# A change to a kernel

A Trainium2 kernel in raw Bass. Each change is traced through the code before it is run; then its result is given, and at the end why.

## The inputs

From the reference program:

~~~python
kernel_name = 'mk_cond_resid_d2_seqx_r4_52c477'
_drawn_inputs = setup_inputs
def setup_inputs(seed: int=0):
    np.random.seed(seed)
    _w = jnp.asarray
    def _rec_inputs():
        import jax
        import jax.numpy as jnp
        _rk = jax.random.key(seed)
        x = -0.000125 + 0.9999 * jax.random.normal(jax.random.fold_in(_rk, 1), (8, 256, 1024), jnp.float32)
        _lenS = 256 - jax.random.randint(jax.random.fold_in(_rk, 7), (8,), 0, max(1, 256 // 4) + 1, jnp.int32)
        _lenS2 = 256 - jax.random.randint(jax.random.fold_in(_rk, 8), (8,), 0, max(1, 256 // 4) + 1, jnp.int32)
        itok_B_0_7 = jax.random.randint(jax.random.fold_in(_rk, 11), (8,), 0, 8, jnp.int32)
        itok_B_0_15 = jax.random.randint(jax.random.fold_in(_rk, 12), (8,), 0, 16, jnp.int32)
        return (x, itok_B_0_7, itok_B_0_15)
    x, itok_B_0_7, itok_B_0_15 = _rec_inputs()
    def _L0_cond_setup():
        import jax, jax.numpy as jnp
        import numpy as np
        TOP_K = 2
        LANG_BIAS = 5.0
        SCALING = 32.0 / 16.0
        LANGUAGE_PAD_ID = -1
        key = jax.random.key(seed)
        ks = jax.random.split(key, 6)
        B, T, D, O, E, R = (4, 512, 1024, 1024, 8, 16)
        x = jax.random.normal(ks[0], (B, T, D), dtype=jnp.float32)
        language_ids = jax.random.randint(ks[1], (B,), 0, E).astype(jnp.int64)
        W = jax.random.normal(ks[2], (O, D), dtype=jnp.float32) * (1.0 / np.sqrt(D))
        Wr = jax.random.normal(ks[3], (E, D), dtype=jnp.float32) * (1.0 / np.sqrt(D))
        A = jax.random.normal(ks[4], (E, R, D), dtype=jnp.float32) * (1.0 / np.sqrt(D))
        Bm = jax.random.normal(ks[5], (O, R), dtype=jnp.float32) * 0.0
        Bm = jnp.broadcast_to(Bm, (E, O, R)) + jax.random.normal(ks[5], (E, O, R), dtype=jnp.float32) * 0.02
        return {'x': x, 'language_ids': language_ids, 'W': W, 'Wr': Wr, 'A': A, 'B': Bm}
    _L0_cond_all = _L0_cond_setup()
    _L0_cond_in = {k: v for k, v in _L0_cond_all.items() if k in ('W', 'Wr', 'A', 'B')}
    del _L0_cond_all
    def _L1_cond_setup():
        import jax, jax.numpy as jnp
        import numpy as np
        MAX_LORAS = 16
        IN, OUT = (1024, 1024)
        B, S = (8, 512)
        key = jax.random.key(seed)
        k1, k2, k3 = jax.random.split(key, 3)
        x = jax.random.normal(k1, (B, S, IN), dtype=jnp.float32)
        adapter_ids = jax.random.randint(k2, (B,), 0, MAX_LORAS)
        weight = jax.random.normal(k3, (MAX_LORAS, OUT, IN), dtype=jnp.float32) * 0.02
        return {'x': x, 'adapter_ids': adapter_ids, 'weight': weight}
    _L1_cond_all = _L1_cond_setup()
    _L1_cond_in = {k: v for k, v in _L1_cond_all.items() if k in ('weight',)}
    del _L1_cond_all
    return {'x': x, 'itok_B_0_7': itok_B_0_7, 'itok_B_0_15': itok_B_0_15, 'L0_cond_W': _L0_cond_in['W'], 'L0_cond_Wr': _L0_cond_in['Wr'], 'L0_cond_A': _L0_cond_in['A'], 'L0_cond_B': _L0_cond_in['B'], 'L1_cond_weight': _L1_cond_in['weight']}
def setup_inputs(seed=0):
    import zlib
    import numpy as np
    out = dict(_drawn_inputs(seed))
    spreads = {}
    factors = {'L0_cond_Wr': 4.977}
    for name, (base, spread) in spreads.items():
        noise = np.random.default_rng([zlib.crc32(name.encode()), seed]).standard_normal(out[name].shape)
        drawn = base * np.exp(spread * noise) if base else spread * noise
        out[name] = jnp.asarray(drawn.astype(out[name].dtype))
    for name, factor in factors.items():
        out[name] = (out[name] * factor).astype(out[name].dtype)
    return out
~~~

## The kernel

This version passes the check below. Parts that the changes do not touch are left out, as marked.

~~~python
import concourse.bass as bass
from concourse import mybir
from contextlib import ExitStack
def cond_resid_kernel(nc, x, lang_ids, adapter_ids, w0, wr, a, b, w1, out):
    F32 = mybir.dt.float32
    F32R = mybir.dt.float32r
    I32 = mybir.dt.int32
    U32 = mybir.dt.uint32
    ALU = mybir.AluOpType
    ACT = mybir.ActivationFunctionType
    NB, T, D = x.shape
    E, R, _ = a.shape
    NA = w1.shape[0]
    P = 128
    Q = 4
    S = P // Q
    DQ = D // Q
    M = D // P
    HM = M // 2
    HALF = 512
    XT = HALF // P
    TT = T // P
    SPANS = NB * T // (2 * HALF)
    ER = E * R
    FC = ER + E
    LANG_BIAS = 5.0
    SCALING = 2.0
    GATE_STEPS = 10
    WARM = 44
    FILL = 12
    assert ER == P and M == 8 and T == 2 * P and SPANS == 2 and HALF == HM * P
    ORDER = (1, 2, 6, 7, 5, 4, 3)
    AT = {i: j for j, i in enumerate(ORDER)}
    QUARTERS = ("11", "22", "21", "12")
    ADDED = ("11", "22", "12")
    def product_end(s, i, r=HM - 1):
        first = 16 * (7 * s + AT[i])
        return first + HM * (r + 1) if s == 0 and i in (1, 2) else first + 12 + r + 1
    def k_end(s, i, k):
        return 16 * (7 * s + AT[i]) + HM * (k + 1)
    def x_item(s, h, t):
        return ("x", s, h, t)
    GROUPS = 3
    NW1 = NB * M
    L1_OUTS = NB * 2 * TT
    OUTS = 4
    KEPT = 4
    RAW = 3
    RAW1 = 5
    EARLY = 9
    EARLY_TURNS = 8
    LOADS = ([("a",)] + [x_item(0, 0, t) for t in range(XT)] + [("w", m) for m in range(HM)] +
             [x_item(0, 1, t) for t in range(XT)] + [("w", m) for m in range(HM, M)] + [("b",)] +
             [x_item(1, h, t) for h in range(2) for t in range(XT)])
    N_LOADS = len(LOADS)
    SLOT = {item: k % RAW for k, item in enumerate(LOADS)}
    for n in range(NW1):
        SLOT["w1", n] = (N_LOADS + n) % RAW if n < EARLY else (n - EARLY + RAW) % RAW1
    ALL_LOADS = LOADS + [("w1", n) for n in range(NW1)]
    TURN_AT = {item: k for k, item in enumerate(ALL_LOADS)}
    FILLS, BEFORE = {}, {}
    for s in range(RAW1):
        here = [item for item in ALL_LOADS if SLOT[item] == s]
        for k, item in enumerate(here):
            FILLS[item] = k + 1
            BEFORE[item] = here[k - 1] if k else None
    PIECES = [("xt", t) for t in range(XT)] + [("wt", r) for r in range(HM)]
    PIECES += [("x", 0, 6, t) for t in range(XT)] + [("u", 6, r) for r in range(HM)]
    PIECES += [("u", 7, r) for r in range(HM)] + [("x", 0, 7, k) for k in range(HM)] + [("b",)]
    for i in (5, 4, 3):
        PIECES += [("bd",)] if i == 4 else []
        PIECES += [("u", i, r) for r in range(HM)] + [("x", 0, i, k) for k in range(HM)]
    for i in ORDER:
        PIECES += [("x", 1, i, k) for k in range(HM)]
    PIECE_AT = {p: k for k, p in enumerate(PIECES)}
    RING = 8
    UNITS = []
    for s in range(SPANS):
        for i in ORDER:
            if s == 0 and i in (1, 2):
                continue
            for k in range(HM):
                UNITS += [(s, i, k, low) for low in range(2 if i in (1, 2, 6) else 1)]
    UNIT_AT = {u: n for n, u in enumerate(UNITS)}
    x_rows = x.rearrange("n t d -> (n t) d")
    out_rows = out.rearrange("n t d -> (n t) d")
    a_rows = a.rearrange("e r d -> (e r) d")
    w1_rows = w1.rearrange("n o i -> (n o) i")
    b_pairs = b.rearrange("(c e) (s k) r -> c s e (k r)", c=Q, s=S)
    x1_kept = nc.dram_tensor("x1_kept", [NB, P, M, T], F32, kind="Internal").ap()
    ctx = ExitStack()
    with ctx:
        def sb(name, shape, dt=F32):
            return ctx.enter_context(nc.sbuf_tensor(name, shape, dt))
        def sem(name):
            return ctx.enter_context(nc.semaphore(name))
        OP = HM * HALF
        W_SHAPE, X_SHAPE, RING_SHAPE = [P, 10 * OP], [P, M, D], [P, RING, HALF]
        with nc.sbuf_tensor("weights_f32", W_SHAPE, F32) as weights_f, \
                nc.sbuf_tensor("turned_w_f32", X_SHAPE, F32) as turned_wf, \
                nc.sbuf_tensor("tokens_f32", X_SHAPE, F32) as tokens_f, \
                nc.sbuf_tensor("ring_f32", RING_SHAPE, F32) as ring_f:
            pass
        weights, turned_w = sb("weights", W_SHAPE, F32R), sb("turned_w", X_SHAPE, F32R)
        tokens, ring = sb("tokens", X_SHAPE, F32R), sb("ring", RING_SHAPE, F32R)
        sums13 = sb("sums13", [P, HM, HALF])
        sums2 = sb("sums2", [P, HM, HALF])
        bT_hi, bT_lo = sb("bT_hi", [ER, D], F32R), sb("bT_lo", [ER, D], F32R)
        bd_hi, bd_lo = sb("bd_hi", [ER, HALF], F32R), sb("bd_lo", [ER, HALF], F32R)
        gT_hi, gT_lo = sb("gT_hi", [ER, 2, HALF], F32R), sb("gT_lo", [ER, 2, HALF], F32R)
        fac = sb("fac", [P, M, ER + S])
        raw = sb("raw", [P, RAW, D])
        stage = sb("stage", [P, 2, D])
        ident = sb("ident", [P, P])
# ... lines 115 to 120 left out
        GT = 2 * XT
# ... lines 122 to 130 left out
        banks = ctx.enter_context(nc.psum_tensor("banks", [P, 8, HALF], F32))
        PLACES = ("1h", "1l", "2h", "2l", "6l", "4h", "7h", "5h", "6h", "3h")
        def op_at(name):
            return PLACES.index(name) * OP
        def u_whole(i, low):
            at = op_at(f"{i}{'hl'[low]}")
            return weights[:, at:at + OP].rearrange("p (r f) -> p r f", r=HM)
        def quarter_w(i, r, of=turned_wf):
            return of[:, r + (HM if i in (4, 5) else 0), (HALF if i in (3, 4) else 0):][:, 0:HALF]
        def u_part(i, r, low):
            if low and i in (7, 5, 4, 3):
                return quarter_w(i, r, turned_w)
            return u_whole(i, low)[:, r]
# ... lines 144 to 147 left out
        def s2_sum(r):
            return sums2[:, r]
        t2_early = weights_f[:, op_at("4h"):op_at("4h") + OP].rearrange("p (m f) -> p m f", m=HM)
        def quarter_x(h, m, of=tokens_f):
            return of[:, h * XT:(h + 1) * XT, m * P:(m + 1) * P]
        def half_x(h, t, last):
            return tokens_f[:, h * XT + t, last * HALF:(last + 1) * HALF]
        def own_place(i, k, of):
            h, m = {7: (1, k), 5: (0, k), 4: (0, HM + k), 3: (1, HM + k)}[i]
            return quarter_x(h, m, of)
        def unit(s, i, k, low, of=ring):
            return of[:, UNIT_AT[s, i, k, low] % RING].rearrange("p (t f) -> p t f", t=XT)
        def x_part(s, i, k, low):
            if s == 0 and i in (1, 2):
                return (early_lo if low else early_hi)[:, (HM if i == 2 else 0) + k].rearrange("p (t f) -> p t f", t=XT)
            if low and i in (7, 5, 4, 3):
                return own_place(i, k, tokens)
            return unit(s, i, k, low)
        assert [UNIT_AT[0, 6, k, low] for k in range(HM) for low in range(2)] == list(range(RING))
        def t2_by_tile(t, low):
            return ring[:, low::2, t * P:(t + 1) * P]
        def sides(p):
            kind = p[0]
            if kind == "xt":
                t = p[1]
                cut = slice(t * P, (t + 1) * P)
                return (tokens_f[:, t].rearrange("p (m f) -> p m f", m=M), early_hi[:, :, cut], early_lo[:, :, cut])
            if kind == "wt":
                r = p[1]
                pairs = weights[:, 0:4 * OP].rearrange("p (i l r f) -> p i l r f", i=2, l=2, r=HM)
# ... lines 178 to 182 left out
            if kind == "u":
                _, i, r = p
                return s2_sum(r) if i == 6 else quarter_w(i, r), u_part(i, r, 0), u_part(i, r, 1)
            _, s, i, k = p
            if (s, i) == (0, 6):
                return t2_early[:, :, k * P:(k + 1) * P], t2_by_tile(k, 0), t2_by_tile(k, 1)
            if i in (1, 2):
                return quarter_x(0, (HM if i == 2 else 0) + k), unit(s, i, k, 0), unit(s, i, k, 1)
            src = unit(s, i, k, 1, ring_f) if i == 6 else own_place(i, k, tokens_f)
            return src, x_part(s, i, k, 0), x_part(s, i, k, 1)
        def main_bank(s, r):
            return banks[:, (4 * s + r) % 8, :]
        def side_bank(s, r):
            return banks[:, (4 * s + 4 + r) % 8, :]
        def feature_bank(s, h, t):
            return (0 if s else 4) + 2 * h + t // 2
        def features_of(s, h):
            at = feature_bank(s, h, 0)
            return banks[:, at:at + 2, 0:2 * FC]
        def gT_ps(s):
            at = 0 if s else 4
            return banks[:, at:at + 2, :]
        def kept_slot(e):
            return stage[:].rearrange("p a (b f) -> p (a b) f", b=2)[:, e % KEPT]
        wr_raw = sums2[:, 0, 0:2 * P]
        spare = stage[:].rearrange("p s f -> p (s f)")
        h_all = spare[:, 0:GT * FC].rearrange("p (j f) -> p j f", j=GT)
        def scratch(k):
            at = GT * FC + k * GT * E
            return spare[:, at:at + GT * E].rearrange("p (j e) -> p j e", j=GT)
        logits, top, hot1, hot2, gates = (scratch(k) for k in range(5))
        raw_loaded = [sem(f"raw_loaded{s}") for s in range(RAW1)]
        wr_loaded = sem("wr_loaded")
        lang_loaded = sem("lang_loaded")
        adapters_loaded = sem("adapters_loaded")
        wr_zeroed = sem("wr_zeroed")
        consts = sem("consts")
        ones_added = sem("ones_added")
        transposed = sem("transposed")
        fac_done = sem("fac_done")
        setup = sem("setup")
        t1_done = sem("t1_done")
        t2_done = sem("t2_done")
        t3_done = sem("t3_done")
        t4_done = sem("t4_done")
        s1_done = sem("s1_done")
        s2_done = sem("s2_done")
        s3_done = sem("s3_done")
        s4_done = sem("s4_done")
        bd_summed = sem("bd_summed")
        hi_done = sem("hi_done")
        lo_done = sem("lo_done")
        steps = sem("steps")
        featured = sem("featured")
        h_copied = sem("h_copied")
        gate_steps = sem("gate_steps")
# ... lines 239 to 260 left out
        def quarter_at(s, quarter, r):
            return 16 * s + HM * QUARTERS.index(quarter) + r
        def added_at(s, quarter, r):
            return 12 * s + HM * ADDED.index(quarter) + r
        def featured_at(s, h, t):
            return GT * s + XT * h + t
        def w1_part(g, low):
            if g % GROUPS == 2:
                return turned_w[:, HM * low:HM * (low + 1)].rearrange("p s (m f) -> p (s m) f", m=2)
            at = 4 * OP * (g % GROUPS) + 2 * OP * low
            return weights[:, at:at + 2 * OP].rearrange("p (m f) -> p m f", m=M)
        def w1_dest(n, low):
            return w1_part(n // HM, low)[:, :, (n % HM) * P:(n % HM + 1) * P]
        W1_TURNS = 4
        TURN_SLOT = [n % 2 if n < EARLY_TURNS else (n - EARLY_TURNS + 2) % W1_TURNS for n in range(NW1)]
        TURN_BEFORE = [max((k for k in range(n) if TURN_SLOT[k] == TURN_SLOT[n]), default=None) for n in range(NW1)]
        def w1_turn(n):
            at = 8 * OP + TURN_SLOT[n] * D
            return weights_f[:, at:at + D]
        def x1_place(row, low, of=tokens):
            at = (row % 2) * XT + (0 if low else 2)
            return of[:, at:at + 2]
        def x1_landed(row):
            if row == 0:
                return x1_place(row, 1, tokens_f)
            if row == 1:
                return turned_wf[:, HM:HM + 2]
            return stage[:] if row % 2 == 0 else sums2[:].rearrange("p (s a) f -> p s (a f)", s=2)
        def x1_part(row, low):
            return x1_place(row, low).rearrange("p s (m f) -> p (s m) f", m=HM)
        def raw_tile(slot):
            return raw[:, slot] if slot < RAW else ring_f[:, 2 * (slot - RAW):2 * (slot - RAW) + 2]\
                .rearrange("p s f -> p (s f)")
        def l1_bank(o):
            return banks[:, (o + 4) % 8, :]
        block = ctx.enter_context(nc.Block())
        @block.sync
        def _(sp):
            def fill(item, rows):
                s = SLOT[item]
                for c in range(Q):
                    sp.dma_start(raw_tile(s)[c * S:(c + 1) * S, :].rearrange("p (q j) -> p q j", q=Q),
                                 rows[:, :, c * DQ:(c + 1) * DQ]).then_inc(raw_loaded[s], 16)
            def load(item):
                if BEFORE[item]:
                    sp.wait_ge(transposed, TURN_AT[BEFORE[item]] + 1)
                if item[0] == "b":
                    for c in range(Q):
                        sp.dma_start(raw_tile(SLOT[item])[c * S:(c + 1) * S, :].rearrange("p (e f) -> p e f", e=E // Q),
                                     b_pairs[c]).then_inc(raw_loaded[SLOT[item]], 16)
                elif item[0] == "a":
                    fill(item, a_rows[:, :].rearrange("(q s) d -> s q d", s=S))
                elif item[0] == "x":
                    t0 = item[1] * 2 * HALF + item[2] * HALF + item[3] * P
                    fill(item, x_rows[t0:t0 + P, :].rearrange("(q s) d -> s q d", s=S))
                else:
                    fill(item, w0.rearrange("(q m s) d -> m s q d", m=M, s=S)[item[1]])
            def load_w1(n):
                item = ("w1", n)
                if BEFORE[item]:
                    sp.wait_ge(transposed, TURN_AT[BEFORE[item]] + 1)
                else:
                    sp.wait_ge(steps, product_end(1, 3))
                fill(item, w1_rows[bass.ds(ids[n // M] * D, D), :].rearrange("(q m s) d -> m s q d", m=M, s=S)[n % M])
            for item in LOADS:
                load(item)
            sp.wait_ge(adapters_loaded, 16)
            ids = [sp.value_load(adapters[0:1, r:r + 1], min_val=0, max_val=NA - 1) for r in range(NB)]
            for n in range(NW1):
                load_w1(n)
        @block.gpsimd
        def _(pool):
            nc.gpsimd.memset(wr_raw, 0.0).then_inc(wr_zeroed, 1)
            nc.gpsimd.memset(ident[:], 0.0).then_inc(consts, 1)
            nc.gpsimd.iota(iota_i[:], [[1, E]], base=0, channel_multiplier=0).then_inc(consts, 1)
            pool.wait_ge(consts, 1)
            nc.gpsimd.affine_select(out=ident[:], in_=ident[:], compare_op=ALU.not_equal, fill=1.0, base=0,
                                    pattern=[[-1, P]], channel_multiplier=1).then_inc(consts, 1)
            pool.wait_ge(consts, 3)
            def add_ones(item):
                m = item[1] % M
                spot = raw_tile(SLOT[item]).rearrange("p (q j) -> p q j", q=Q)[:, :, m * S:(m + 1) * S]
                pool.wait_ge(raw_loaded[SLOT[item]], FILLS[item] * (Q * 16))
                nc.gpsimd.tensor_tensor(spot, spot, ident[:].rearrange("p (q j) -> p q j", q=Q), ALU.add)\
                    .then_inc(ones_added, 1)
            def make_t1(t):
                pool.wait_ge(transposed, TURN_AT[x_item(0, 1, t)] + 1)
                pool.wait_ge(featured, featured_at(0, 0, t) + 1)
                if t == 0:
                    pool.wait_ge(lo_done, PIECE_AT["wt", HM - 1] + 1)
                else:
                    pool.wait_ge(t2_done, t)
                nc.gpsimd.tensor_tensor(half_x(0, t, 0), half_x(1, t, 0), half_x(0, t, 0), ALU.subtract)\
                    .then_inc(t1_done, 1)
            for m in range(HM):
                add_ones(("w", m))
            make_t1(0)
            make_t1(1)
            make_t1(2)
            add_ones(("w", HM))
            make_t1(3)
            for r in range(1, HM):
                add_ones(("w", HM + r))
            def make_s1(r):
                pool.wait_ge(gate_steps, GATE_STEPS)
                a21, a22 = quarter_w(5, r), quarter_w(4, r)
                nc.gpsimd.tensor_tensor(a21, a21, a22, ALU.add).then_inc(s1_done, 1)
            for r in range(HM):
                make_s1(r)
            for n in range(NW1):
                add_ones(("w1", n))
        @block.vector
        def _(dve):
            def turn(item):
                src = raw_tile(SLOT[item])
                if item[0] == "w":
                    dve.wait_ge(ones_added, item[1] + 1)
                    dst = turned_wf[:, item[1]]
                else:
                    dve.wait_ge(raw_loaded[SLOT[item]], FILLS[item] * (Q * 16))
                if item[0] == "b":
                    dve.wait_ge(steps, product_end(0, 2))
                    nc.vector.transpose(b_turned.rearrange("p (m q k) -> p k q m", m=M, q=Q),
                                        src.rearrange("p (e k r) -> p k e r", e=E // Q, r=R)).then_inc(transposed, 1)
                    return
                if item[0] == "a":
                    nc.vector.transpose(fac[:, :, 0:ER].rearrange("p m (q s) -> p q m s", q=Q),
                                        src.rearrange("p (q m j) -> p q m j", q=Q, m=M)).then_inc(transposed, 1)
                    return
                if item[0] == "x":
                    if item[1] == 1:
                        dve.wait_ge(steps, product_end(0, 3 if item[2] else 4))
                    dst = tokens_f[:, item[2] * XT + item[3]]
                nc.vector.transpose(dst.rearrange("p (m q s) -> p q m s", m=M, q=Q),
                                    src.rearrange("p (q m j) -> p q m j", q=Q, m=M)).then_inc(transposed, 1)
            def low(p):
                dve.wait_ge(hi_done, PIECE_AT[p] + 1)
                if p[0] == "u" and p[1] == 4:
                    dve.wait_ge(s1_done, p[2] + 1)
                if p[0] == "u" and p[1] == 7:
                    dve.wait_ge(s2_done, p[2] + 1)
                if p[0] == "x" and p[2] == 3:
                    dve.wait_ge(t3_done, (p[1] + 1) * XT)
                _, high_part, low_part = sides(p)
                nc.vector.tensor_tensor(low_part, sides(p)[0], high_part.bitcast(F32), ALU.subtract).then_inc(lo_done, 1)
            def lows(kind, *which):
                for r in range(HM):
                    low((kind, *which, r))
            def make_t1(s, t):
                dve.wait_ge(transposed, TURN_AT[x_item(s, 1, t)] + 1)
                dve.wait_ge(featured, featured_at(s, 0, t) + 1)
                dve.wait_ge(lo_done, PIECE_AT[("x", 1, 1, HM - 1) if s else ("xt", t)] + 1)
                nc.vector.tensor_tensor(half_x(0, t, 0), half_x(1, t, 0), half_x(0, t, 0), ALU.subtract)\
                    .then_inc(t1_done, 1)
            def make_t2(s, k):
                if s == 0:
                    dve.wait_ge(t1_done, k + 1)
                    dst, b22, t1 = t2_early[:, :, k * P:(k + 1) * P], half_x(1, k, 1), half_x(0, k, 0)
                    b22, t1 = (v.rearrange("p (m f) -> p m f", m=HM) for v in (b22, t1))
                else:
                    dve.wait_ge(t1_done, 2 * XT)
                    dve.wait_ge(steps, k_end(*UNITS[UNIT_AT[1, 6, k, 1] - RING][0:3]))
                    dst, b22, t1 = unit(1, 6, k, 1, ring_f), quarter_x(1, HM + k), quarter_x(0, k)
                nc.vector.tensor_tensor(dst, b22, t1, ALU.subtract).then_inc(t2_done, 1)
            def make_t3(s, t):
                dve.wait_ge(featured, featured_at(s, 1, t) + 1)
                dve.wait_ge(t1_done, s * XT + t + 1)
                nc.vector.tensor_tensor(half_x(1, t, 0), half_x(1, t, 1), half_x(1, t, 0), ALU.subtract)\
                    .then_inc(t3_done, 1)
            def make_t4(s, k):
                dve.wait_ge(t2_done, s * HM + k + 1)
                if s == 0:
                    b21 = half_x(0, k, 1).rearrange("p (m f) -> p m f", m=HM)
                    t2 = t2_early[:, :, k * P:(k + 1) * P]
                else:
                    b21, t2 = quarter_x(0, HM + k), unit(1, 6, k, 1, ring_f)
                nc.vector.tensor_tensor(b21, b21, t2, ALU.subtract).then_inc(t4_done, 1)
            def sum_bd():
                nc.vector.tensor_tensor(bd_sum, b_turned[:, 0:HALF], b_turned[:, HALF:D], ALU.subtract)\
                    .then_inc(bd_summed, 1)
            def make_s4(r):
                dve.wait_ge(s2_done, r + 1)
                a12 = quarter_w(3, r)
                nc.vector.tensor_tensor(a12, a12, s2_sum(r), ALU.subtract).then_inc(s4_done, 1)
            def make_s3(r):
                dve.wait_ge(transposed, TURN_AT["w", HM + r] + 1)
                dve.wait_ge(lo_done, PIECE_AT["wt", r] + 1)
                a11, a21 = quarter_w(7, r), quarter_w(5, r)
                nc.vector.tensor_tensor(a11, a11, a21, ALU.subtract).then_inc(s3_done, 1)
            def make_s2(r):
                dve.wait_ge(s3_done, r + 1)
                nc.vector.tensor_tensor(s2_sum(r), quarter_w(4, r), quarter_w(7, r), ALU.subtract).then_inc(s2_done, 1)
            def make_gates(s):
                at = lambda step: s * GATE_STEPS + step
# ... lines 455 to 465 left out
                dve.wait_ge(gate_steps, at(2))
                nc.vector.tensor_tensor(drop[:], top[:, :, 1], largest[:], ALU.subtract).then_inc(drop_ready, 1)
                for j in range(GT):
                    last_index = nc.vector.max_index(top_i[:, j, :], top[:, j, :], logits[:, j, :])
# ... lines 470 to 494 left out
            def gT_low(s):
                dve.wait_ge(gT_hi_done, s + 1)
                nc.vector.tensor_tensor(gT_lo[:], gT_ps(s), gT_hi[:].bitcast(F32), ALU.subtract).then_inc(gT_done, 1)
            def add_p1(s, r):
                dve.wait_ge(steps, product_end(s, 2, r))
                dve.wait_ge(p1_copied, HM * s + r + 1)
                nc.vector.tensor_tensor(sums13[:, r], side_bank(s, r), sums13[:, r], ALU.add).then_inc(p1_added, 1)
            def add_up(s, quarter, r):
                dve.wait_ge(lora_done, quarter_at(s, quarter, r) + 1)
                if quarter == "11":
                    dve.wait_ge(p1_added, HM * s + r + 1)
                elif quarter == "22":
                    dve.wait_ge(u3_copied, HM * s + r + 1)
                else:
# ... lines 509 to 514 left out
            def x1_low(row):
                for j in range(2):
                    dve.wait_ge(x1_hi_done, 2 * row + j + 1)
                    nc.vector.tensor_tensor(x1_place(row, 1)[:, j], x1_landed(row)[:, j],
                                            x1_place(row, 0)[:, j].bitcast(F32), ALU.subtract).then_inc(x1_ready, 1)
            def turn_w1(n):
                item = ("w1", n)
                dve.wait_ge(ones_added, M + n + 1)
                if TURN_BEFORE[n] is not None:
                    dve.wait_ge(w1_ready, TURN_BEFORE[n] + 1)
                else:
                    dve.wait_ge(steps, product_end(1, 6 if TURN_SLOT[n] < 2 else 3))
                nc.vector.transpose(w1_turn(n).rearrange("p (m q s) -> p q m s", m=M, q=Q),
                                    raw_tile(SLOT[item]).rearrange("p (q m j) -> p q m j", q=Q, m=M))\
                    .then_inc(transposed, 1)
            def low_w1(n):
                dve.wait_ge(w1_hi_done, n + 1)
                nc.vector.tensor_tensor(w1_dest(n, 1), w1_turn(n).rearrange("p (m f) -> p m f", m=M),
                                        w1_dest(n, 0).bitcast(F32), ALU.subtract).then_inc(w1_ready, 1)
            turn(("a",))
            turn(x_item(0, 0, 0))
            dve.wait_ge(wr_loaded, Q * 16)
            nc.vector.transpose(fac[:, :, ER:ER + S], wr_raw.rearrange("p (m j) -> p m j", m=M)).then_inc(fac_done, 1)
            turn(x_item(0, 0, 1))
            low(("xt", 0))
            dve.wait_ge(consts, 3)
            nc.vector.tensor_copy(iota_f[:], iota_i[:]).then_inc(setup, 1)
            dve.wait_ge(lang_loaded, 16)
            nc.vector.tensor_copy(lang_f[:], lang_i[:]).then_inc(setup, 1)
            turn(x_item(0, 0, 2))
            dve.wait_ge(setup, 2)
            nc.vector.tensor_tensor(bias[:], iota_f[:].unsqueeze(1).to_broadcast([P, NB, E]),
                                    lang_f[:].unsqueeze(2).to_broadcast([P, NB, E]), ALU.is_equal).then_inc(setup, 1)
            low(("xt", 1))
            dve.wait_ge(setup, 3)
            nc.vector.tensor_scalar(bias[:], bias[:], LANG_BIAS, None, ALU.mult).then_inc(setup, 1)
            turn(x_item(0, 0, 3))
            low(("xt", 2))
            turn(("w", 0))
            low(("xt", 3))
            turn(("w", 1))
            low(("wt", 0))
            turn(("w", 2))
            low(("wt", 1))
            turn(("w", 3))
            low(("wt", 2))
            turn(x_item(0, 1, 0))
            low(("wt", 3))
            turn(x_item(0, 1, 1))
            make_t2(0, 0)
            turn(x_item(0, 1, 2))
            low(("x", 0, 6, 0))
            make_t2(0, 1)
            turn(x_item(0, 1, 3))
            low(("x", 0, 6, 1))
            make_t2(0, 2)
            turn(("w", 4))
            low(("x", 0, 6, 2))
            make_t2(0, 3)
            make_s3(0)
            make_s2(0)
            turn(("w", 5))
            low(("x", 0, 6, 3))
            make_s3(1)
            make_s2(1)
            low(("u", 6, 0))
            turn(("w", 6))
            make_s3(2)
            make_s2(2)
            low(("u", 6, 1))
            turn(("w", 7))
            make_s3(3)
            make_s2(3)
            low(("u", 6, 2))
            for t in range(XT):
                make_t3(0, t)
                if t == 0:
                    low(("u", 6, 3))
            lows("u", 7)
            for r in range(HM):
                make_s4(r)
            lows("x", 0, 7)
            dve.wait_ge(setup, 4)
            make_gates(0)
            add_p1(0, 0)
            add_p1(0, 1)
            turn(("b",))
            add_p1(0, 2)
            add_p1(0, 3)
            low(("b",))
            gT_low(0)
            def span(s):
                if s == 0:
                    lows("u", 5)
                low(("x", s, 5, 0))
# ... lines 610 to 638 left out
                if s == 0:
                    for t in range(XT):
                        turn(x_item(1, 0, t))
                else:
                    low_w1(4)
# ... lines 644 to 650 left out
            low(("x", 1, 1, 1))
            turn(x_item(1, 1, 0))
            for r in range(HM):
                add_up(0, "12", r)
            for t in range(1, XT):
                turn(x_item(1, 1, t))
            low(("x", 1, 1, 2))
            low(("x", 1, 1, 3))
# ... lines 659 to 666 left out
                make_t4(1, k)
                if k:
                    low(("x", 1, 6, k - 1))
            low(("x", 1, 6, 3))
            for r in range(HM):
                add_p1(1, r)
            lows("x", 1, 7)
            gT_low(1)
            span(1)
            x1_low(0)
            for r in range(HM):
                add_up(1, "12", r)
            x1_low(1)
            turn_w1(8)
            turn_w1(9)
            low_w1(8)
            for n in range(10, NW1):
                turn_w1(n)
                low_w1(n - 1)
                if n > M + 2 and n % M == 2:
                    x1_low(n // M)
            low_w1(NW1 - 1)
        @block.scalar
        def _(act):
            act.wait_ge(wr_zeroed, 1)
            for c in range(Q):
                act.dma_start(wr_raw[c * S:c * S + E, :], wr[:, c * DQ:(c + 1) * DQ]).then_inc(wr_loaded, 16)
            act.dma_start(lang_i[:], lang_ids.partition_broadcast(P)).then_inc(lang_loaded, 16)
            act.dma_start(adapters[:], adapter_ids.unsqueeze(0)).then_inc(adapters_loaded, 16)
            def high(p):
                kind = p[0]
                if kind == "xt":
                    act.wait_ge(transposed, TURN_AT[x_item(0, 0, p[1])] + 1)
                elif kind == "wt":
                    act.wait_ge(transposed, TURN_AT["w", p[1]] + 1)
                elif kind == "b":
                    act.wait_ge(transposed, TURN_AT["b",] + 1)
                elif kind == "bd":
                    act.wait_ge(bd_summed, 1)
                elif kind == "u":
                    _, i, r = p
                    if i == 6:
                        act.wait_ge(s2_done, r + 1)
                        act.wait_ge(steps, product_end(0, 1))
                    elif i == 7:
                        act.wait_ge(s3_done, r + 1)
                        act.wait_ge(steps, product_end(0, 1))
                    elif i == 5:
                        act.wait_ge(s1_done, r + 1)
                        act.wait_ge(steps, product_end(0, 2))
                    elif i == 4:
                        act.wait_ge(transposed, TURN_AT["w", HM + r] + 1)
                        act.wait_ge(t4_done, XT)
                    else:
                        act.wait_ge(s4_done, r + 1)
                        act.wait_ge(lo_done, PIECE_AT["bd",] + 1)
                else:
                    _, s, i, k = p
                    if i == 6:
                        act.wait_ge(t2_done, HM * s + k + 1)
                    elif i == 7:
                        act.wait_ge(t3_done, (s + 1) * XT)
                    elif i == 5:
                        act.wait_ge(t1_done, (s + 1) * XT)
                    elif i == 4:
                        act.wait_ge(t4_done, s * HM + (HM if s == 0 else k + 1))
                    else:
                        act.wait_ge(transposed, TURN_AT[x_item(s, 1 if i == 3 else 0, XT - 1)] + 1)
                    if UNIT_AT[s, i, k, 0] >= RING:
                        last = UNITS[UNIT_AT[s, i, k, 0] - RING]
                        act.wait_ge(steps, k_end(*last[0:3]))
                    if i in (1, 2):
                        last = UNITS[UNIT_AT[s, i, k, 1] - RING]
                        act.wait_ge(steps, k_end(*last[0:3]))
                nc.scalar.activation(sides(p)[1], sides(p)[0], ACT.Copy).then_inc(hi_done, 1)
            def highs(kind, *which):
                for r in range(HM):
                    high((kind, *which, r))
            def copy_h(s, h):
                act.wait_ge(featured, featured_at(s, h, XT - 1) + 1)
                if s:
                    for slot in range(KEPT):
                        act.wait_ge(kept[slot], HM * 16)
                nc.scalar.activation(h_all[:, h * XT:(h + 1) * XT, :].rearrange("p (k i) f -> p k (i f)", i=2),
                                     features_of(s, h), ACT.Copy).then_inc(h_copied, 1)
            def exponentials(s):
                act.wait_ge(drop_ready, s + 1)
                nc.scalar.activation(second[:], drop[:], ACT.Exp).then_inc(second_ready, 1)
            def gT_high(s):
                act.wait_ge(gT_turned, s + 1)
                if s:
                    act.wait_ge(lora_done, 16)
                nc.scalar.activation(gT_hi[:], gT_ps(s), ACT.Copy).then_inc(gT_hi_done, 1)
            def copy_p1(s, r):
                act.wait_ge(steps, product_end(s, 1, r))
                if s:
                    act.wait_ge(summed_up, added_at(0, "22", r) + 1)
                nc.scalar.activation(sums13[:, r], main_bank(s, r), ACT.Copy).then_inc(p1_copied, 1)
            def copy_u2(s, r):
                act.wait_ge(steps, product_end(s, 6, r))
                if s:
                    act.wait_ge(summed_up, added_at(0, "12", r) + 1)
                else:
                    act.wait_ge(s4_done, r + 1)
                    act.wait_ge(lo_done, PIECE_AT["u", 6, r] + 1)
                nc.scalar.activation(sums2[:, r], main_bank(s, r), ACT.Copy).then_inc(u2_copied, 1)
            def copy_u3(s, r):
                act.wait_ge(steps, product_end(s, 7, r))
                act.wait_ge(summed_up, added_at(s, "11", r) + 1)
                nc.scalar.activation(sums13[:, r], main_bank(s, r), ACT.Copy).then_inc(u3_copied, 1)
            def keep(s, quarter, r):
                e = quarter_at(s, quarter, r)
                m = r + (HM if quarter[0] == "2" else 0)
                row = s * (NB // 2) + (HALF // T if quarter[1] == "2" else 0)
                if quarter == "21":
                    act.wait_ge(c21_copied, HM * s + r + 1)
                else:
                    act.wait_ge(summed_up, added_at(s, quarter, r) + 1)
                act.dma_start(x1_kept[row:row + HALF // T, :, m, :].rearrange("n p t -> p n t"),
                              kept_slot(e).rearrange("p (n t) -> p n t", t=T)).then_inc(kept[e % KEPT], 16)
            def keep_all(s, quarter):
                for r in range(HM):
                    keep(s, quarter, r)
            def copy_c21(s, r):
                e = quarter_at(s, "21", r)
                act.wait_ge(lora_done, e + 1)
                act.wait_ge(kept[e % KEPT], e // KEPT * 16)
                nc.scalar.activation(kept_slot(e), main_bank(s, r), ACT.Copy).then_inc(c21_copied, 1)
            def load_x1(row):
                if row < 2:
                    act.wait_ge(steps, product_end(1, 4))
                elif row == 3:
                    act.wait_ge(summed_up, added_at(1, "12", HM - 1) + 1)
                elif row >= 4:
                    act.wait_ge(x1_ready, 2 * (row - 1))
                for slot in range(KEPT):
                    act.wait_ge(kept[slot], (HM if row in (0, 1, 3) else 2 * HM) * 16)
                act.dma_start(x1_landed(row).rearrange("p s f -> p (s f)"),
                              x1_kept[row].rearrange("p m t -> p (m t)")).then_inc(x1_loaded[row % 2], 16)
            def x1_high(row):
                act.wait_ge(x1_loaded[row % 2], (row // 2 + 1) * 16)
                if row == 1:
                    act.wait_ge(steps, product_end(1, 3))
                elif row >= 2:
                    act.wait_ge(l1_ready, (row - 1) * 2 * TT)
                for j in range(2):
                    nc.scalar.activation(x1_place(row, 0)[:, j], x1_landed(row)[:, j],
                                         ACT.Copy).then_inc(x1_hi_done, 1)
            def high_w1(n):
                g = n // HM
                act.wait_ge(transposed, TURN_AT["w1", n] + 1)
                if g < GROUPS:
                    act.wait_ge(steps, product_end(1, (2, 4, 3)[g]))
                else:
                    act.wait_ge(l1_ready, (g - GROUPS + 1) * TT)
                nc.scalar.activation(w1_dest(n, 0), w1_turn(n).rearrange("p (m f) -> p m f", m=M), ACT.Copy)\
                    .then_inc(w1_hi_done, 1)
# ... lines 824 to 927 left out
        def _(pe):
# ... lines 929 to 931 left out
            def features(s, h):
                if s == 0 and h == 0:
                    pe.wait_ge(fac_done, 1)
                for t in range(XT):
                    if s and t % 2 == 0:
                        pe.wait_ge(c21_copied, 2 * h + t // 2 + 1)
                    pe.wait_ge(transposed, TURN_AT[x_item(s, h, t)] + 1)
                    xT = tokens_f[:, h * XT + t].rearrange("p (m f) -> p m f", m=M)
                    ps = banks[:, feature_bank(s, h, t), (t % 2) * FC:(t % 2 + 1) * FC]
                    for m in range(M):
                        mm = nc.tensor.matmul(ps, xT[:, m, :], fac[:, m, 0:FC], start=m == 0, stop=m == M - 1)
                    mm.then_inc(featured, 1)
            def step(s, i, k, r, bank, first):
                ps = bank.rearrange("p (t f) -> p t f", t=XT)
                u_hi, u_lo = (u_part(i, r, low)[:, k * P:(k + 1) * P] for low in range(2))
                x_hi, x_lo = x_part(s, i, k, 0), x_part(s, i, k, 1)
                nc.tensor.matmul(ps, u_hi, x_hi, start=first and k == 0, stop=False, skip_group_check=True)
                nc.tensor.matmul(ps, u_hi, x_lo, start=False, stop=False, skip_group_check=True)
                nc.tensor.matmul(ps, u_lo, x_hi, start=False, stop=k == HM - 1, skip_group_check=True)\
                    .then_inc(steps, 1)
            def lora(s, quarter, r):
                m = r + (HM if quarter[0] == "2" else 0)
                half = 1 if quarter[1] == "2" else 0
                ps = main_bank(s, r) if quarter == "21" else side_bank(s, r)
                c = slice(m * P, (m + 1) * P)
                b_hi, b_lo = (bd_hi[:, c], bd_lo[:, c]) if quarter == "12" else (bT_hi[:, c], bT_lo[:, c])
                nc.tensor.matmul(ps, b_hi, gT_hi[:, half, :], start=quarter == "11", stop=False, skip_group_check=True)
                nc.tensor.matmul(ps, b_hi, gT_lo[:, half, :], start=False, stop=False, skip_group_check=True)
                nc.tensor.matmul(ps, b_lo, gT_hi[:, half, :], start=False, stop=True,
                                 skip_group_check=True).then_inc(lora_done, 1)
            def turn_gated(s):
                pe.wait_ge(gate_steps, (s + 1) * GATE_STEPS)
                pe.wait_ge(p1_added, HM * s + 2)
                for j in range(GT):
                    turn_g = nc.tensor.transpose(gT_ps(s)[:, j // XT, (j % XT) * P:(j % XT + 1) * P],
                                                 h_all[:, j, 0:ER], ident[:])
                turn_g.then_inc(gT_turned, 1)
            def whole_piece(s, i, k):
                pe.wait_ge(lo_done, PIECE_AT["x", s, i, HM - 1 if (s, i) == (0, 6) else k] + 1)
                if s == 0 and k == 0:
                    pe.wait_ge(lo_done, PIECE_AT["u", i, HM - 1] + 1)
            def first_products():
                for r in range(HM):
                    pe.wait_ge(lo_done, PIECE_AT["wt", r] + 1)
                    for k in range(HM):
                        step(0, 1, k, r, main_bank(0, r), True)
                features(0, 1)
                for r in range(HM):
                    pe.wait_ge(h_copied, 1 + r // 2)
                    for k in range(HM):
                        step(0, 2, k, r, side_bank(0, r), True)
            def product(s, i, wait_bank, first, bank, ks=range(HM)):
                for k in ks:
                    whole_piece(s, i, k)
                    for r in range(HM):
                        if k == 0:
                            wait_bank(r)
                        step(s, i, k, r, bank(s, r), first)
            def span(s):
# ... lines 991 to 994 left out
                pe.wait_ge(gT_done, s + 1)
                pe.wait_ge(lo_done, PIECE_AT["b",] + 1)
                for r in range(HM):
                    pe.wait_ge(p1_added, HM * s + r + 1)
# ... lines 999 to 1005 left out
                product(s, 3, lambda r: pe.wait_ge(summed_up, added_at(s, "22", r) + 1), False, side_bank)
                pe.wait_ge(lo_done, PIECE_AT["bd",] + 1)
                for r in range(HM):
                    lora(s, "12", r)
# ... lines 1010 to 1040 left out
_INS = ['x', 'itok_B_0_7', 'itok_B_0_15', 'L0_cond_W', 'L0_cond_Wr', 'L0_cond_A', 'L0_cond_B', 'L1_cond_weight']
_OUTS = [((8, 256, 1024), 'float32')]
def kernel(**inputs):
# ... lines 1044 to 1049 left out
    for name in _INS:
        a = _np.ascontiguousarray(inputs[name])
        arrays[f"in_{name}_dram"] = a
        args.append(nc.dram_tensor(f"in_{name}_dram", a.shape, _mybir.dt.from_np(a.dtype), kind="ExternalInput").ap())
    for i, (shape, dtype) in enumerate(_OUTS):
        dt = _mybir.dt.from_np(_np.dtype(dtype))
        args.append(nc.dram_tensor(f"out_{i}_dram", shape, dt, kind="ExternalOutput").ap())
# ... lines 1057 to 1061 left out
~~~

## The check

Each version is built for the chip and then run in the instruction-level simulator with its race detector on. The run must end, and the outputs must be finite and agree with the reference within bounds. A version can fail by a data race, a semaphore race, a deadlock, NaN or inf, wrong values, a read of memory that it has not written, or a refusal by the build. The simulator fills memory that was never written with NaN and refuses most reads of bytes that still belong to an earlier tile.

## Change 1, to the kernel above

~~~diff
--- before.py
+++ after.py
@@ -53,13 +53,14 @@
              [x_item(0, 1, t) for t in range(XT)] + [("w", m) for m in range(HM, M)] + [("b",)] +
              [x_item(1, h, t) for h in range(2) for t in range(XT)])
     N_LOADS = len(LOADS)
-    SLOT = {item: k % RAW for k, item in enumerate(LOADS)}
+    FRONT = 7
+    SLOT = {item: k if k < FRONT else (k - FRONT) % RAW for k, item in enumerate(LOADS)}
     for n in range(NW1):
-        SLOT["w1", n] = (N_LOADS + n) % RAW if n < EARLY else (n - EARLY + RAW) % RAW1
+        SLOT["w1", n] = (N_LOADS - FRONT + n) % RAW if n < EARLY else (n - EARLY + RAW) % RAW1
     ALL_LOADS = LOADS + [("w1", n) for n in range(NW1)]
     TURN_AT = {item: k for k, item in enumerate(ALL_LOADS)}
     FILLS, BEFORE = {}, {}
-    for s in range(RAW1):
+    for s in range(FRONT):
         here = [item for item in ALL_LOADS if SLOT[item] == s]
         for k, item in enumerate(here):
             FILLS[item] = k + 1
@@ -211,7 +212,7 @@
             at = GT * FC + k * GT * E
             return spare[:, at:at + GT * E].rearrange("p (j e) -> p j e", j=GT)
         logits, top, hot1, hot2, gates = (scratch(k) for k in range(5))
-        raw_loaded = [sem(f"raw_loaded{s}") for s in range(RAW1)]
+        raw_loaded = [sem(f"raw_loaded{s}") for s in range(FRONT)]
         wr_loaded = sem("wr_loaded")
         lang_loaded = sem("lang_loaded")
         adapters_loaded = sem("adapters_loaded")
@@ -293,14 +294,21 @@
                 .rearrange("p s f -> p (s f)")
         def l1_bank(o):
             return banks[:, (o + 4) % 8, :]
+        def fill(engine, item, rows, parts=range(Q)):
+            s = SLOT[item]
+            for c in parts:
+                engine.dma_start(raw_tile(s)[c * S:(c + 1) * S, :].rearrange("p (q j) -> p q j", q=Q),
+                                 rows[:, :, c * DQ:(c + 1) * DQ]).then_inc(raw_loaded[s], 16)
+        def rows_of(item):
+            if item[0] == "a":
+                return a_rows[:, :].rearrange("(q s) d -> s q d", s=S)
+            if item[0] == "x":
+                t0 = item[1] * 2 * HALF + item[2] * HALF + item[3] * P
+                return x_rows[t0:t0 + P, :].rearrange("(q s) d -> s q d", s=S)
+            return w0.rearrange("(q m s) d -> m s q d", m=M, s=S)[item[1]]
         block = ctx.enter_context(nc.Block())
         @block.sync
         def _(sp):
-            def fill(item, rows):
-                s = SLOT[item]
-                for c in range(Q):
-                    sp.dma_start(raw_tile(s)[c * S:(c + 1) * S, :].rearrange("p (q j) -> p q j", q=Q),
-                                 rows[:, :, c * DQ:(c + 1) * DQ]).then_inc(raw_loaded[s], 16)
             def load(item):
                 if BEFORE[item]:
                     sp.wait_ge(transposed, TURN_AT[BEFORE[item]] + 1)
@@ -308,21 +316,18 @@
                     for c in range(Q):
                         sp.dma_start(raw_tile(SLOT[item])[c * S:(c + 1) * S, :].rearrange("p (e f) -> p e f", e=E // Q),
                                      b_pairs[c]).then_inc(raw_loaded[SLOT[item]], 16)
-                elif item[0] == "a":
-                    fill(item, a_rows[:, :].rearrange("(q s) d -> s q d", s=S))
-                elif item[0] == "x":
-                    t0 = item[1] * 2 * HALF + item[2] * HALF + item[3] * P
-                    fill(item, x_rows[t0:t0 + P, :].rearrange("(q s) d -> s q d", s=S))
-                else:
-                    fill(item, w0.rearrange("(q m s) d -> m s q d", m=M, s=S)[item[1]])
+                else:
+                    fill(sp, item, rows_of(item))
             def load_w1(n):
                 item = ("w1", n)
                 if BEFORE[item]:
                     sp.wait_ge(transposed, TURN_AT[BEFORE[item]] + 1)
                 else:
                     sp.wait_ge(steps, product_end(1, 3))
-                fill(item, w1_rows[bass.ds(ids[n // M] * D, D), :].rearrange("(q m s) d -> m s q d", m=M, s=S)[n % M])
-            for item in LOADS:
+                fill(sp, item, w1_rows[bass.ds(ids[n // M] * D, D), :].rearrange("(q m s) d -> m s q d", m=M, s=S)[n % M])
+            for item in LOADS[:FRONT]:
+                fill(sp, item, rows_of(item), (0, 1))
+            for item in LOADS[FRONT:]:
                 load(item)
             sp.wait_ge(adapters_loaded, 16)
             ids = [sp.value_load(adapters[0:1, r:r + 1], min_val=0, max_val=NA - 1) for r in range(NB)]
@@ -352,6 +357,15 @@
                     pool.wait_ge(t2_done, t)
                 nc.gpsimd.tensor_tensor(half_x(0, t, 0), half_x(1, t, 0), half_x(0, t, 0), ALU.subtract)\
                     .then_inc(t1_done, 1)
+            def make_s3(r):
+                pool.wait_ge(transposed, TURN_AT["w", HM + r] + 1)
+                pool.wait_ge(lo_done, PIECE_AT["wt", r] + 1)
+                if r == 0:
+                    pool.wait_ge(t2_done, XT)
+                else:
+                    pool.wait_ge(s2_done, r)
+                a11, a21 = quarter_w(7, r), quarter_w(5, r)
+                nc.gpsimd.tensor_tensor(a11, a11, a21, ALU.subtract).then_inc(s3_done, 1)
             for m in range(HM):
                 add_ones(("w", m))
             make_t1(0)
@@ -361,6 +375,7 @@
             make_t1(3)
             for r in range(1, HM):
                 add_ones(("w", HM + r))
+                make_s3(r - 1)
             def make_s1(r):
                 pool.wait_ge(gate_steps, GATE_STEPS)
                 a21, a22 = quarter_w(5, r), quarter_w(4, r)
@@ -552,8 +567,8 @@
             low(("xt", 2))
             turn(("w", 0))
             low(("xt", 3))
+            low(("wt", 0))
             turn(("w", 1))
-            low(("wt", 0))
             turn(("w", 2))
             low(("wt", 1))
             turn(("w", 3))
@@ -571,18 +586,16 @@
             turn(("w", 4))
             low(("x", 0, 6, 2))
             make_t2(0, 3)
-            make_s3(0)
-            make_s2(0)
             turn(("w", 5))
             low(("x", 0, 6, 3))
-            make_s3(1)
+            make_s2(0)
+            turn(("w", 6))
+            low(("u", 6, 0))
             make_s2(1)
-            low(("u", 6, 0))
-            turn(("w", 6))
-            make_s3(2)
+            turn(("w", 7))
+            low(("u", 6, 1))
             make_s2(2)
-            low(("u", 6, 1))
-            turn(("w", 7))
+            dve.wait_ge(s3_done, HM - 1)
             make_s3(3)
             make_s2(3)
             low(("u", 6, 2))
@@ -688,10 +701,16 @@
             low_w1(NW1 - 1)
         @block.scalar
         def _(act):
+            for item in LOADS[:2]:
+                fill(act, item, rows_of(item), (2, 3))
             act.wait_ge(wr_zeroed, 1)
             for c in range(Q):
                 act.dma_start(wr_raw[c * S:c * S + E, :], wr[:, c * DQ:(c + 1) * DQ]).then_inc(wr_loaded, 16)
+            for item in LOADS[2:4]:
+                fill(act, item, rows_of(item), (2, 3))
             act.dma_start(lang_i[:], lang_ids.partition_broadcast(P)).then_inc(lang_loaded, 16)
+            for item in LOADS[4:FRONT]:
+                fill(act, item, rows_of(item), (2, 3))
             act.dma_start(adapters[:], adapter_ids.unsqueeze(0)).then_inc(adapters_loaded, 16)
             def high(p):
                 kind = p[0]
~~~

### Trace

**Step 1. The diff, in order.**
- SLOT, FRONT = 7: the first seven LOADS get slots 0 to 6, later ones cycle over 0 to 2. The w1 formula shifts by FRONT. FILLS and BEFORE now cover seven slots.
- raw_loaded grows from 5 to 7 semaphores.
- fill and rows_of leave the sync block. Sync issues parts (0, 1) of the first seven items, then load() for the rest.
- load_w1 calls the shared fill; its two waits keep their text.
- gpsimd gains make_s3(r) for r = 0, 1, 2, between its add_ones calls.
- vector: low(("wt", 0)) moves ahead of turn(("w", 1)); make_s3(0..2) leave, and only make_s3(3) stays behind a wait on s3_done.
- scalar issues parts (2, 3) of the first seven items, among its small loads.

**Step 2. Slots by hand.** LOADS has 1+4+4+4+4+1+8 = 26 items. Slots 0..6 hold a, x(0,0,0), x(0,0,1), x(0,0,2), x(0,0,3), w0, w1 (rows of L0). Then w2 takes 0, w3 takes 1, x(0,1,0) takes 2, and so on; item 25 takes (25-7)%3 = 0. The w1 items n = 0..8 take (19+n)%3 = 1, 2, 0, 1, 2, 0, 1, 2, 0. Item n = 9 takes (0+3)%5 = 3, n = 10 takes 4, n = 11 takes 0. raw_tile(3..6) is ring_f pairs 0-1, 2-3, 4-5, 6-7; the ring has 8 units, so the index stays in bounds.

**Step 3. Is the split fill counted rightly?** Two transfers from sync and two from scalar add 4*16 = 64 to raw_loaded[s]. The readers wait for FILLS*(Q*16) = 64, which only all four can meet. The Trainium skill's DMA page warns that intermediate values mean nothing; no reader uses one. The second fill of slot 0 (w2) waits `transposed >= TURN_AT[a] + 1`, and turn(a) itself waited for 64, so fills never mix. The seven include no "b", so rows_of covers them. Closed.

**Step 4. Can the early ring loads meet ring writes?** The first printed ring write is high(("x",0,6,0)), into ring[:, 0::2, 0:P], which touches all four pairs. It waits `t2_done >= 1`. make_t2(0,0) waits t1_done >= 1, and gpsimd's make_t1(0) waits lo_done for ("wt", 3), hence hi_done for it, hence transposed for w3, which is count 9. The turns of x(0,0,2), x(0,0,3), w0 and w1 are counts 4 to 7. add_ones on w0 and w1 precedes those turns through ones_added. So the landing tiles are spent before the ring is written.

**Step 5. Does the new s3 handover lock up?** Trip r = 0: gpsimd does add_ones(w5), then waits transposed for w4, lo_done for wt 0 and t2_done >= 4. Vector reaches make_t2(0,3) after turn(w4), and turn(w5) needs only the add_ones already issued. make_s2(0) waits s3_done >= 1. Trip r = 1: add_ones(w6), then s2_done >= 1; vector's turn(w6) needs no s3. Trip r = 2: add_ones(w7) comes before the wait on s2_done >= 2, so turn(w7) runs; make_s2(2) waits s3_done >= 3. Vector then waits s3_done >= 3 and adds the fourth itself, so the mixed increments are ordered.

low(("u",6,0)) needs s2_done >= 1 and product_end(0,1) = 16 steps, which depend on the wt lows, all earlier. Operands are float32 in SBUF, legal for gpsimd, and partitions are not crossed. The lo_done wait for ("wt", r) follows the low's own read, so the overwrite of a11 is safe. No cycle.

**Step 6. Moved low(("wt",0)).** It waits hi_done 5, which needs transposed for w0, already issued. The orders of lo_done and transposed still match PIECES and TURN_AT. Closed.

**Step 7. What happens to BEFORE for slots 3 and 4 at the tail?** The lines are:

`if BEFORE[item]: sp.wait_ge(transposed, TURN_AT[BEFORE[item]] + 1)`
`else: sp.wait_ge(steps, product_end(1, 3))`

Before the change slots 3 and 4 were first filled by w1 items 9 and 10, so BEFORE was None and sync waited steps >= 16*(7+6)+16 = 224, the end of the last ring reader. Now BEFORE[("w1", 9)] is x(0,0,2) and BEFORE[("w1", 10)] is x(0,0,3). Their waits are transposed >= 4 and >= 5, met near the start of the kernel. The else branch is never reached by any item.

**Step 8. What else holds those loads back?** Sync is in order. Item 8 sits in slot 0 after item 5, so its issue waits transposed >= 26+5+1 = 32, that is turn_w1(5). Items 9 and 10 then go out without another effective wait.

What does turn_w1(5) depend on? TURN_SLOT[5] = 1 and TURN_BEFORE[5] = 3, so w1_ready >= 4, which needs low_w1(3), hence high_w1(3), with g = 0: steps >= product_end(1, 2). The first turns wait product_end(1, 6) = 16*(7+2)+16 = 160. Nothing printed for turn 5 reaches beyond 160.

**Step 9. Who uses ring 0 to 3 then?** Span 0 has 24 units and span 1 has 40. Units (1,7,k) are 48..51 in ring slots 0..3; (1,5,k) are 52..55 in 4..7; (1,4,k) are 56..59 in slots 0..3; (1,3,k) are 60..63 in 4..7. Scalar writes the (1,4) units after product (1,7) frees them, and the PE reads them through product (1,4), which ends at 16*(7+5)+16 = 208. Item 9 writes ring 0-1 and item 10 writes ring 2-3, exactly those units. At 160 steps product (1,7) has not even read its units.

**Step 10. Could vector's program order close it?** low_w1(4) waits high_w1(4), with g = 1: steps >= product_end(1, 4) = 208. If turn_w1(5) stood after it, ring 0..3 would be finished with. Span's body is partly left out, so the place of turn_w1(5) is not visible. The printed tail pairs `turn_w1(n)` with `low_w1(n - 1)`, the turn first, and turn 5 needs nothing from low 4. In that arrangement turn 5 comes before the wait for 208. No semaphore wait in load_w1 itself supplies the order.

**Step 11. Weighing.** The split fills, the early ring landing and the s3 handover close. The fault is the lost `steps` wait for items 9 and 10: a DMA write into ring 0..3 with no printed order after the PE's reads, or scalar's and vector's use, of the span 1 units. Wrong values could follow, but the unordered access is met first. The remaining doubt is the left-out place of turn_w1(5). The forecast is a data race on the ring.

Verdict before the run: it fails with a data race (chance of passing: 12 in 100).

### Result

The version failed with a data race.

~~~text
RaceCondition: Single-core race (core 0)
WRITE(ring_f32) without proper synchronization with prior op READ(ring) which is PE instruction #860, but this WRITE is only synchronized with PE instructions through #788. The current op is SDMA packets on HWDGE queue of SP (qSPDynamicHW) engines 0,1,2,3,4,5,6,7,8,9,10,11,12,13,14,15 (#126 on engine 0).
Prior Instruction I-4547 :  PE Matmult out=[dt.float32@banks_set+3584:[[4096, 128], [1, 512]]] in=[dt.float32r@ring_set:[[4096, 128], [1, 512]], dt.float32r@turned_w_set+7680:[[8192, 128], [1, 128]]] start_tensor_calc=False stop_tensor_calc=False tile_size=(128, 128) tile_position=(0, 0)  update:S[steps]++1
Current Instruction I-432 :  SP DMACopy out=[dt.float32@ring_f32_set:[[4096, 32], [256, 4], [1, 256]], R64[SP_bcreg0_lo:SP_bcreg0_hi]] in=[dt.float32@in_L1_cond_weight_dram_set:R[SP_tmp_430][[1024, 32], [262144, 4], [1, 256]], R64[SP_bcreg0_lo:SP_bcreg0_hi]] queue=qSPDynamicHW mode=Copy oob_is_err=True cce_op=AluOpType.bypass single_packet=False ant_dge_precooked=True  update:S[raw_loaded3]+=16
~~~

## Trying a fix

Steps 7 to 9 found it. raw_loaded3 marks w1 item 9, landing in ring 0-1. The matmul reads ring 0, with turned_w+7680 = 7*1024+512 giving i = 4, r = 3, k = 0: step 196, before the lost 224. Items 9 and 10 both need that wait restored.

~~~diff
--- before.py
+++ after.py
@@ -323,5 +323,5 @@
                 if BEFORE[item]:
                     sp.wait_ge(transposed, TURN_AT[BEFORE[item]] + 1)
-                else:
+                if SLOT[item] >= RAW and BEFORE[item][0] != "w1":
                     sp.wait_ge(steps, product_end(1, 3))
                 fill(sp, item, w1_rows[bass.ds(ids[n // M] * D, D), :].rearrange("(q m s) d -> m s q d", m=M, s=S)[n % M])
~~~

Only w1 items 9 and 10 have a slot of at least RAW whose previous item is not w1, so both now wait for steps 224, past every ring read. Every w1 item has a BEFORE, so the index is safe. Turns 0 to 8 need neither load, and turn 9 follows span(1), so no cycle appears. The split fills and the shared s3_done count seem ordered; left-out lines carry the remaining doubt. Chance of passing: 90 in 100.

The patched version passed the check.

The pass bears out the restored wait and shows no second fault; the patched version was not run on a chip. It cures the fault and keeps the seven-slot start whole. By the printed units, 208 steps would do for ring 0 to 3, so 224 is 16 steps more, as before the change. No printed place besides `load_w1` lost such a wait.

## Why change 1 failed

A transfer into memory that another engine reads must be ordered after that reader's last use, by a wait for its count or through other waits that imply it; the turn of a slot's earlier item says nothing of the ring's other users. Before the change the `else` branch supplied this. The Trainium skill's overview calls unsynced concurrent access to the same memory a real hazard: on a chip (not run), L1 weight bytes could replace tokens the PE still has to read.

The trace in hindsight. The forecast was right. Step 7 decided it, and steps 8 and 9 carried it to ring units 0 to 3.

Steps 8 and 10 rested on left-out lines for the place of `turn_w1(5)`. The result settles that nothing there orders item 9 after product (1,4). It also shows that the real order is likely later than the 160 which step 8 found in print: #788 is 72 instructions before #860, and at three matmuls a step that is at most 24 steps before step 196. Item 10's race is not reported by name; the patched version gives it the same wait.

To carry over. When a change lets early loads use buffer slots that formerly had no previous occupant, recheck every branch on "has a predecessor": the wait in its other arm may have guarded the memory's other users, not the slot.
